# A change to a kernel

A Trainium2 kernel in raw Bass. Each change is traced through the code before it is run; then its result is given, and at the end why.

## The inputs

From the reference program:

~~~python
kernel_name = 'mk_audio_tower_d2_tok_audfeat768_r4_24239d'
~~~

The reference program's inputs, by name, type and shape:

~~~text
x: float32 [4, 64, 750]
L0_tok_w_t3: float32 [1, 4, 3]
L0_tok_b_t3: float32 [1]
L0_tok_w_c3: float32 [1, 4, 3]
L0_tok_b_c3: float32 [1]
L0_tok_w_t5: float32 [1, 4, 5]
L0_tok_b_t5: float32 [1]
L0_tok_w_c5: float32 [1, 4, 5]
L0_tok_b_c5: float32 [1]
L0_tok_w_t7: float32 [1, 4, 7]
L0_tok_b_t7: float32 [1]
L0_tok_w_c7: float32 [1, 4, 7]
L0_tok_b_c7: float32 [1]
L0_attn_Wq: float32 [192, 192]
L0_attn_Wk: float32 [192, 192]
L0_attn_Wv: float32 [192, 192]
L0_attn_Wo: float32 [192, 192]
L0_ffn_norm_w: float32 [192]
L0_ffn_router_w: float32 [8, 192]
L0_ffn_gate_w: float32 [8, 384, 192]
L0_ffn_up_w: float32 [8, 384, 192]
L0_ffn_down_w: float32 [8, 192, 384]
L1_attn_wq: float32 [192, 768]
L1_attn_wk: float32 [192, 768]
L1_attn_wv: float32 [192, 768]
L1_attn_wproj: float32 [768, 192]
L1_attn_bproj: float32 [192]
L1_attn_rk_v: float32 [30, 64]
L1_attn_rk_h: float32 [30, 64]
L1_attn_rv_v: float32 [30, 64]
L1_attn_rv_h: float32 [30, 64]
L1_ffn_Ws: float32 [192, 8]
L1_ffn_bs: float32 [8]
L1_ffn_W1: float32 [8, 192, 768]
L1_ffn_b1: float32 [8, 768]
L1_ffn_W2: float32 [8, 768, 192]
L1_ffn_b2: float32 [8, 192]
~~~

## The kernel

This version passes the check below. Parts that the changes do not touch are left out, as marked.

~~~python
import itertools
import numpy as np
import concourse.bass as bass
from concourse import mybir
from contextlib import ExitStack
F32 = mybir.dt.float32
F32R = mybir.dt.float32r
I32 = mybir.dt.int32
U32 = mybir.dt.uint32
ALU = mybir.AluOpType
ACT = mybir.ActivationFunctionType
AX = mybir.AxisListType
# ... lines 13 to 15 left out
CH, P = 6, 125
NT = B * CH
# ... lines 18 to 60 left out
        at = 3 - width // 2
# ... lines 62 to 72 left out
        self.eng, self.sem, self.n = eng, sem, 0
# ... lines 74 to 88 left out
NE, SLOT = 8, 128
BEHIND = 5
BELOW = 23424
def token_mixer_and_attention(nc, keep, A, h, ident, W4, st, w1, wr, row):
    ctx = ExitStack()
    with ctx:
        def sb(name, shape, dt=F32):
            return ctx.enter_context(nc.sbuf_tensor(name, shape, dt))
        def sem(name):
            return keep.enter_context(nc.semaphore(name))
# ... lines 99 to 134 left out
        S = sb("S", [128, L])
# ... lines 136 to 172 left out
        s_w1, s_wh = [sem(f"s_w1_{e}") for e in range(NE)], sem("s_wh")
# ... lines 174 to 177 left out
        def _(sp):
# ... lines 179 to 197 left out
            def first_weights(e):
                sp.dma_start(w1[:, e, 1, :].bitcast(F32), A["m0_w1"][0:128, e]).then_inc(s_w1[e], 16)
                sp.dma_start(w1[0:64, e, 3, :].bitcast(F32), A["m0_w1"][128:E, e]).then_inc(s_w1[e], 16)
# ... lines 201 to 211 left out
        def _(pool):
# ... lines 213 to 235 left out
            for e in range(BEHIND, NE):
                pool.memset(w1[64:128, e, 3, :].bitcast(F32), 0.0)
            pool.memset(w4[64:128, :, 3, :].bitcast(F32), 0.0).then_inc(s_cst, 1)
            pool.wait_ge(s_cst, 2)
            for j in range(3):
                pool.wait_ge(s_w4hi, j + 1)
                pool.tensor_tensor(w4[:, j, 1, :], raw[:, j, 0, :], w4[:, j, 0, :].bitcast(F32), ALU.subtract
                                   ).then_inc(s_w4lo, 1)
                pool.wait_ge(s_w4lo, 2 * j + 1)
                pool.tensor_tensor(w4[0:64, j, 3, :], raw[0:64, j, 1, :], w4[0:64, j, 2, :].bitcast(F32), ALU.subtract
# ... lines 246 to 248 left out
            pool.tensor_tensor(diag[:], ident[0:D, 0:D].unsqueeze(1).broadcast_to([D, 12, D]),
                               rtc[:, 0, :].unsqueeze(2).broadcast_to([D, 12, D]), ALU.mult).then_inc(s_diag, 1)
# ... lines 251 to 253 left out
            for e in range(BEHIND):
                last = pool.memset(w1[64:128, e, 3, :].bitcast(F32), 0.0)
            last.then_inc(s_cst, 1)
            pool.wait_ge(s_cst, 3)
            for t in range(NT):
# ... lines 259 to 261 left out
                pool.tensor_tensor(hk, hk, hm[:, b, c, :].unsqueeze(2).broadcast_to([P, 3, D]), ALU.add
# ... lines 263 to 398 left out
        def _(act):
# ... lines 400 to 433 left out
            def round_weights(e):
                act.wait_ge(s_w1[e], 32)
                nc.scalar.activation(w1[:, e, 0, :], w1[:, e, 1, :].bitcast(F32), ACT.Copy)
                nc.scalar.activation(w1[64:128, e, 2, :], w1[0:64, e, 3, :].bitcast(F32), ACT.Copy)
                nc.scalar.activation(w1[0:64, e, 2, :], w1[0:64, e, 3, :].bitcast(F32), ACT.Copy).then_inc(s_wh, 1)
# ... lines 439 to 445 left out
            for e in range(BEHIND, NE):
                round_weights(e)
            act.wait_ge(s_basis, 1)
            for k in range(3):
                rows, slot = (slice(0, D), slice(D, 2 * D))[k % 2], k // 2
                last = nc.scalar.activation(vu[rows, slot].rearrange("d b i r -> d (b i) r"),
                                            basis[:, k, :, :].rearrange("d b i -> d (b i)").unsqueeze(2).broadcast_to(
# ... lines 453 to 463 left out
            round_weights(0)
            round_weights(1)
            for b in range(B):
# ... lines 467 to 474 left out
                if b < B - 1:
                    round_weights(b + 2)
# ... lines 477 to 483 left out
        def _(dve):
# ... lines 485 to 488 left out
            def rest_of_weights(e, part):
                dve.wait_ge(s_wh, (e - BEHIND) % NE + 1)
                if part == 0:
                    v.tensor_tensor(w1[:, e, 1, :], w1[:, e, 1, :].bitcast(F32), w1[:, e, 0, :].bitcast(F32),
                                    ALU.subtract)
                else:
                    v.tensor_tensor(w1[0:64, e, 3, :], w1[0:64, e, 3, :].bitcast(F32), w1[0:64, e, 2, :].bitcast(F32),
                                    ALU.subtract)
# ... lines 497 to 501 left out
            v.scalar_tensor_tensor(xc.rearrange("p c b d -> p (c b) d"),
                                   rs[:].rearrange("p b c -> p (b c)").unsqueeze(2).broadcast_to([P, NT, D]), -1.0 / D,
# ... lines 504 to 520 left out
            v.tensor_copy(statT[:, :, 1:4, 0:17], statT[:, :, 0:1, 0:17].broadcast_to([P, CH, 3, 17])).then_inc(s_rep, 1)
# ... lines 522 to 532 left out
            link(v.tensor_tensor(rtc[:, 0, :], rtc[:, 0, :], bm[0:D, 0, :], ALU.subtract))
            v.tensor_tensor(rtc[:, 1, :], rtc[:, 0, :], rtc[:, 0, :], ALU.mult).then_inc(s_usq, 1)
            link(v.tensor_copy(basis[:, :, :, 0], rtc[:, 0, :].rearrange("d (b k) -> d k b", k=3)))
            for k in range(3):
                rows, slot = (slice(0, D), slice(D, 2 * D))[k % 2], k // 2
                for a in range(3):
                    v.tensor_copy(qku[rows, 0, slot, :, 3 * a:3 * a + 3],
                                  basis[:, k, :, a:a + 1].broadcast_to([D, B, 3]))
# ... lines 541 to 543 left out
            for b in range(B):
                last = v.scalar_tensor_tensor(
                    hm[:, b], ps[1][0:P, 36 * (b // 2):36 * (b // 2) + 36].rearrange(
                        "p (c z k) -> p c z k", z=2, k=3)[:, :, b % 2, :], 0.5,
                    bm[0:P, 0, 3 * b:3 * b + 3].unsqueeze(1).broadcast_to([P, CH, 3]), ALU.mult, ALU.add)
# ... lines 549 to 554 left out
            link(v.tensor_tensor(ag, hg, mg.unsqueeze(2).broadcast_to([P, NT, 3]), ALU.subtract))
# ... lines 556 to 559 left out
            link(v.tensor_tensor(rs[:], rs[:], v0[0:P, :].unsqueeze(2).broadcast_to([P, B, CH]), ALU.add))
# ... lines 561 to 568 left out
            def product(out, n, a, src):
                link(v.tensor_tensor(pg[:, :, out:out + n], pg[:, :, 1 + a:2 + a].broadcast_to([P, NT, n]),
# ... lines 571 to 584 left out
            rest_of_weights(5, 0)
# ... lines 586 to 594 left out
            rest_of_weights(5, 1)
            for b in range(B):
# ... lines 597 to 600 left out
                for i in range(3):
                    last = v.tensor_tensor(T3[:, i, :].rearrange("r (h e) -> r h e", e=FEAT),
                                           T2[:, b, :].unsqueeze(2).broadcast_to([NR, H0, FEAT]),
                                           ps[(2, 3, 6)[i]][0:NR, 0:E].rearrange("r (h e) -> r h e", e=FEAT), ALU.mult)
                last.then_inc(s_T3, 1)
                rest_of_weights(one, 0)
                rest_of_weights(one, 1)
                if two is not None:
                    rest_of_weights(two, 0)
# ... lines 610 to 614 left out
                if two is not None:
                    rest_of_weights(two, 1)
# ... lines 617 to 623 left out
            for t in range(NT):
# ... lines 625 to 628 left out
                v.tensor_tensor(yn[:, t % 2, :].rearrange("p (h e) -> p h e", e=FEAT),
                                ps[t % 2][0:P, 0:E].rearrange("p (h e) -> p h e", e=FEAT),
                                rden[:, t % 2, :].unsqueeze(2).broadcast_to([P, H0, FEAT]), ALU.mult).then_inc(s_yn, 1)
                if t >= 2:
                    residual(t - 2)
                if t >= 4:
                    statistics(t - 4)
            residual(NT - 2)
            residual(NT - 1)
            for t in range(NT - 4, NT):
                statistics(t)
            dve.wait_ge(s_one, NT)
SLOT_BITS = SLOT.bit_length() - 1
BF16 = mybir.dt.bfloat16
RING = 4
GROUP = 4
# ... lines 645 to 650 stand in the diff
BHI, BLO = 64, 65
NTOK = NT * P
ROW_PARTS = (slice(0, 112), slice(112, P))
class Moe:
    def __init__(self, name, top, width, gated):
        self.name, self.top, self.width, self.gated = name, top, width, gated
        self.tiles = (NT * P * top - NE) // SLOT + NE
        self.turns = (self.tiles - 2) // RING
        self.rest = self.tiles - RING * self.turns
        assert 2 <= self.rest
        self.cols = 2 * width if gated else width
        self.kc = width // 128
        self.wide = E if gated else 2 * E
# ... lines 664 to 670 left out
def moe(nc, keep, A, h, ident, cfg, out, st=None, w1=None, wr=None, row=None, room=None, share=None, Y=None,
        s_back=None, mv=None, rstd=None, X=None):
    name, top, S, turns, rest = cfg.name, cfg.top, cfg.tiles, cfg.turns, cfg.rest
    ctx = ExitStack()
    with ctx:
        def sb(n, shape, dt=F32):
            return ctx.enter_context(nc.sbuf_tensor(f"{name}_{n}", shape, dt))
        def sem(n):
            return keep.enter_context(nc.semaphore(f"{name}_{n}"))
        if not cfg.gated:
            sb("w1_room", [128, NE, 4, cfg.cols], F32R)
            wr, row = sb("wr", [96, 2, 32]), sb("row", [P, NE])
        w2 = sb("w2", [128, NE, cfg.kc, E])
        b2 = None if cfg.gated else sb("b2", [128, NE, E])
        n = sb("n", [P, NT, E]) if cfg.gated else None
        with ExitStack() as late:
            lane1 = late.enter_context(nc.sbuf_tensor(f"{name}_lane1", [P, top, NT, SLOT], BF16))
            xg = late.enter_context(nc.sbuf_tensor(f"{name}_xg", [SLOT, RING, cfg.wide], F32))
            y = late.enter_context(nc.sbuf_tensor(f"{name}_y", [SLOT, RING, E], F32))
            hres = None if cfg.gated else late.enter_context(nc.sbuf_tensor(f"{name}_hres", [SLOT, RING, E], F32))
        xn = sb("xn", [P, NT, E])
        if not cfg.gated:
# ... lines 693 to 699 stand in the diff
        warm = sb("warm", [1, 1])
        iott = sb("iott", [P, S], BF16)
        iotl = sb("iotl", [P, SLOT], BF16)
        padrow = sb("padrow", [128, S])
        who = sb("who", [128, 3, S])
        take = sb("take", [128, RING * (turns + 2)], U32)
        give = sb("give", [128, S], U32)
        rows = sb("rows", [128, RING, 2], U32)
        known = st is not None
        if not known:
            st = sb("st", [P, NT, 6])
        if cfg.gated:
            mv, rstd = sb("mv", [P, NT, 2]), sb("rstd", [P, NT])
# ... lines 713 to 716 left out
        left = sb("left", [P, NT, NE]) if top == 2 else None
        tmp = sb("tmp", [P, NT, NE])
        oh = sb("oh", [P, top, NT, NE])
        msk = sb("msk", [P, NT, NE])
        pe_ = share if cfg.gated else sb("pe", [P, top, NT])
# ... lines 722 to 736 left out
        posf = sb("posf", [P, top, NT])
# ... lines 738 to 740 left out
        xB = None if cfg.gated else sb("xB", [128, 2, SLOT], F32R)
        part = None if cfg.gated else sb("part", [P, PARTS, NT], BF16)
        prob = None if cfg.gated else sb("prob", [128, S])
        tile0 = None if cfg.gated else sb("tile0", [P, top, NT, S], BF16)
        with ExitStack() as first:
            xnT = first.enter_context(nc.sbuf_tensor(f"{name}_xnT", [96, 2 * GROUP, 2, P], F32))
            lgT = first.enter_context(nc.sbuf_tensor(f"{name}_lgT", [128, NT // GROUP, P], F32))
            bias_hi, bias_lo = (None if cfg.gated else first.enter_context(
                nc.sbuf_tensor(f"{name}_bias_{x}", [NE, cfg.cols], F32R)) for x in ("hi", "lo"))
        with ExitStack() as early:
            def table(n, shape, dt):
                return early.enter_context(nc.sbuf_tensor(f"{name}_{n}", shape, dt))
            tile0 = table("tile0", [P, top, NT, S], BF16) if cfg.gated else tile0
            tile1 = table("tile1", [P, top, NT, 2, S], BF16)
        xT = sb("xT", [128, 2, 3, SLOT], F32R)
        act_g = sb("act_g", [SLOT, cfg.width]) if cfg.gated else None
        hid = sb("hid", [SLOT, cfg.width])
        with ExitStack() as early:
            tileP = None if cfg.gated else early.enter_context(
                nc.sbuf_tensor(f"{name}_tileP", [P, NT, PARTS, S], BF16))
# ... lines 761 to 763 left out
        if Y is None:
            Y = nc.dram_tensor(f"{name}_Y", (top * NTOK + (S + RING) * SLOT, E), F32, kind="Internal").ap()
        psX = ctx.enter_context(nc.psum_tensor(f"{name}_psX", [128, 512], F32))
        psG = [ctx.enter_context(nc.psum_tensor(f"{name}_psG{i}", [128, 2, 512], F32)) for i in range(2)]
        nH = cfg.width // 384
        psH = ctx.enter_context(nc.psum_tensor(f"{name}_psH", [128, nH, 512], F32))
        psY = ctx.enter_context(nc.psum_tensor(f"{name}_psY", [128, 512], F32))
        spare = ctx.enter_context(nc.psum_tensor(f"{name}_spare", [128, 512], F32)) if cfg.gated else psH[:, 1]
        s_in = [sem(f"in{j}") for j in range(RING)]
        s_st = [sem(f"st{j}") for j in range(RING)]
        s_w, s_r, s_z, s_X, s_cst = sem("w"), sem("r"), sem("z"), sem("X"), sem("cst")
        s_v, s_ln, s_sd, s_n = sem("v"), sem("ln"), sem("sd"), sem("n")
        s_xn, s_na, s_wt = (sem(k) if cfg.gated else None for k in ("xn", "na", "wt"))
        s_rt, s_rc, s_lg, s_ls, s_ex, s_m, s_rank, s_pos = (sem(k) for k in (
# ... lines 778 to 785 stand in the diff
            "xt", "xc", "gu", "sg", "h", "ht", "hc", "c", "y"))
        s_part, s_prob, s_b2, s_hr, s_wbr = (None if cfg.gated else sem(k) for k in ("part", "prob", "b2", "hr", "wbr"))
        stored = 16 * len(ROW_PARTS) * (B if cfg.gated else B + 1)
        block = ctx.enter_context(nc.Block())
        @block.sync
        def _(sp):
            if not cfg.gated:
                sp.dma_start(wr[:], A[f"{name}_wr"]).then_inc(s_r, 16)
                sp.dma_start(row[:], A[f"{name}_row"].partition_broadcast(P)).then_inc(s_r, 16)
                sp.dma_start(bias_lo[:].bitcast(F32), A[f"{name}_b1"]).then_inc(s_wb, 16)
                for e in range(LOADED, NE):
                    sp.dma_start(w1[:, e, 1, :].bitcast(F32), A[f"{name}_w1"][0:128, e]).then_inc(s_w1[e], 16)
                    sp.dma_start(w1[0:64, e, 3, :].bitcast(F32), A[f"{name}_w1"][128:E, e]).then_inc(s_w1[e], 16)
            def store(tokens, b, to):
# ... lines 800 to 807 left out
            if not cfg.gated:
# ... lines 809 to 811 left out
                for row_, part in ((BHI, bias_hi), (BLO, bias_lo)):
                    sp.dma_start(w1[row_:row_ + 1, :, 3, :].bitcast(F32), part[:].bitcast(F32)).then_inc(s_wbr, 16)
# ... lines 814 to 821 left out
        def _(pool):
# ... lines 823 to 828 left out
            pool.iota(iot128[:], pattern=[[SLOT, NT]], base=0, channel_multiplier=0,
# ... lines 830 to 832 left out
            pool.iota(iotl[:], pattern=[[1, SLOT]], base=0, channel_multiplier=0,
                      allow_small_or_imprecise_dtypes=True)
            pool.iota(num_p[:], pattern=[[0, 1]], base=1, channel_multiplier=1, allow_small_or_imprecise_dtypes=True)
            pool.iota(num_2[:], pattern=[[0, 1]], base=1 + SLOT, channel_multiplier=1,
# ... lines 837 to 839 left out
            pool.iota(padrow[:], pattern=[[SLOT, S]], base=top * NTOK + 1, channel_multiplier=1,
# ... lines 841 to 850 left out
            for j in range(RING):
                row0 = top * NTOK + (S + j) * SLOT
                pool.dma_start(Y[row0:row0 + SLOT, :], zero[:]).then_inc(s_st[j], 16)
            keep.clear_old(pool)
            def gather(j, wanted):
                pool.indirect_dma_start(out=xg[:, j, :], out_offset=None, in_=X,
                                        in_offset=bass.IndirectOffsetOnAxis(ap=wanted, axis=0)
                                        ).then_inc(s_in[j], 16)
            def scatter(j):
                if out is None:
                    pool.indirect_dma_start(
                        out=Y, out_offset=bass.IndirectOffsetOnAxis(ap=rows[:, j, 1:2], axis=0),
                        in_=y[:, j, :], in_offset=None).then_inc(s_st[j], 16)
                else:
                    pool.indirect_dma_start(
# ... lines 866 to 872 stand in the diff
            pool.wait_ge(s_pos, 2)
            with pool.Fori(0, turns) as i:
                for j in range(RING):
                    if cfg.gated:
                        pool.wait_ge(s_xt, RING * i + (j + 1))
                    else:
                        pool.wait_ge(s_hr, RING * i + (j + 1))
                    pool.wait_ge(s_st[j], 16 * i + 16)
                    pool.tensor_copy(rows[:, j, 0:1], take[:, bass.ds(RING * i + (RING + j), 1)]).then_inc(s_col, 1)
                    pool.tensor_copy(rows[:, j, 1:2], give[:, bass.ds(RING * i + j, 1)]).then_inc(s_col, 1)
                    pool.wait_ge(s_col, 2 * RING * i + (2 * j + 2))
                    pool.sem_inc(s_turn, 1)
                    gather(j, rows[:, j, 0:1])
# ... lines 886 to 899 left out
        def _(pe):
# ... lines 901 to 936 left out
            logits(NT // GROUP - 1)
            logits_back(NT // GROUP - 2)
            logits_back(NT // GROUP - 1)
            keep_running(ahead_of["rank"])
            pe.wait_ge(s_m, 1)
            pe.wait_ge(s_cst, 1)
            mm = msk[:].rearrange("p t e -> p (t e)")
            nc.tensor.matmul(psG[0][0:P, 0, 0:NT * NE], tri[:], mm, start=True, stop=True)
            nc.tensor.matmul(psG[0][:, 1, 0:NT * NE], ones[0:P, 0:128], mm, start=True, stop=True).then_inc(s_rank, 1)
            keep_running(ahead_of["list"])
            pe.wait_ge(s_who, 1)
            for k in range(top):
                for t in range(NT):
# ... lines 950 to 956 stand in the diff
                                            tile1[:, k, t, :, :].rearrange("p n s -> p (n s)"),
                                            start=(k == 0 and t == 0), stop=(k == top - 1 and t == NT - 1))
            last.then_inc(s_rank, 1)
            def to_columns(buf):
                nc.tensor.transpose(psX[:, 0:SLOT], xg[:, buf, 0:128], ident[:])
                last = nc.tensor.transpose(psX[0:64, SLOT:2 * SLOT], xg[:, buf, 128:E], ident[:])
                last.then_inc(s_xt, 1)
            def first_products(buf, e, order=FIRST):
                half = cfg.cols // 2
# ... lines 966 to 972 stand in the diff
                        last = nc.tensor.matmul(psG[buf][:, g, 0:half], tokens,
                                                w1[0:rows_, bass.ds(e, 1), k, g * half:(g + 1) * half].rearrange(
                                                    "d o f -> d (o f)"),
                                                start=(x == 0), stop=(x == len(FIRST) - 1))
                    last.then_inc(s_gu, 1)
            def probabilities():
                pe.wait_ge(s_part, 1)
                for t in range(NT):
                    last = nc.tensor.matmul(psY[:, 256:256 + PARTS * S], lane1[:, 0, t, :],
                                            tileP[:, t, :, :].rearrange("p n s -> p (n s)"),
                                            start=(t == 0), stop=(t == NT - 1))
                last.then_inc(s_prob, 1)
            for j in range(2):
                keep_running(ahead_of["second" if j else "gather"])
                pe.wait_ge(s_in[j], 16)
                if j:
                    pe.wait_ge(s_xc, 1)
                to_columns(j)
            pe.wait_ge(s_xc, 1)
            pe.wait_ge(s_eid, 1)
            if cfg.gated:
# ... lines 994 to 1000 stand in the diff
            owner = [nc.tensor.alloc_register(f"{name}_owner{j}") for j in range(2)]
            nc.tensor.reg_load(owner[0], eid[0:1, 0:1])
            first_products(0, nc.tensor.snap(owner[0], min_val=0, max_val=NE - 1), FIRST if cfg.gated else ROUNDED_FIRST)
            if not cfg.gated:
                keep_running(ahead_of["shares"])
                probabilities()
                pe.wait_ge(s_w, 16 * (NE + 1))
            def turn(i, count, ahead):
                for j in range(count):
                    if j < ahead:
                        pe.wait_ge(s_in[(j + 2) % RING], 16 * i + 16 * (1 + (j + 2) // RING))
                        pe.wait_ge(s_xc, RING * i + (j + 2))
                        to_columns((j + 2) % RING)
# ... lines 1014 to 1035 left out
        def _(act):
# ... lines 1037 to 1051 left out
            def round_weights(e):
                if e >= LOADED:
                    act.wait_ge(s_w1[e], 32)
                nc.scalar.activation(w1[:, e, 0, :], w1[:, e, 1, :].bitcast(F32), ACT.Copy)
                nc.scalar.activation(w1[64:128, e, 2, :], w1[0:64, e, 3, :].bitcast(F32), ACT.Copy)
                nc.scalar.activation(w1[0:64, e, 2, :], w1[0:64, e, 3, :].bitcast(F32), ACT.Copy).then_inc(s_wh, 1)
# ... lines 1058 to 1060 left out
                    act.wait_ge(s_lt, t // GROUP - 1)
                nc.scalar.activation(xnT[:, t % (2 * GROUP), :, :].rearrange("d k p -> d (k p)"),
                                     psG[t % 2][0:96, t // 2 % 2, 0:2 * P], ACT.Copy).then_inc(s_rc, 1)
            def logits_out(g):
                act.wait_ge(s_lt, g + 1)
                nc.scalar.activation(lgT[:, g, :], (psY, psX)[g % 2][:, 0:P], ACT.Copy).then_inc(s_lc, 1)
            for t in range(NT):
                turned(t)
                if t % GROUP == GROUP - 1 and t >= 2 * GROUP - 1:
                    logits_out(t // GROUP - 1)
                if cfg.gated:
                    if t % 2 and t + 5 < NT:
                        normalise(t + 5)
                else:
# ... lines 1075 to 1089 stand in the diff
            if not cfg.gated:
                for e in range(SOON + 1, NE):
                    round_weights(e)
            if cfg.gated:
                act.wait_ge(s_num, 1)
                for t in range(NT):
                    nc.scalar.activation(tile1[:, :, t, 1, :], tile0[:, :, t, :], ACT.Copy, scale=float(t)
                                         ).then_inc(s_wt, 1)
            def columns(buf):
                nc.scalar.activation(xT[:, buf, 0, :], psX[:, 0:SLOT], ACT.Copy)
                if not cfg.gated:
                    nc.scalar.activation(xB[0:64, buf, :], psX[0:64, SLOT:2 * SLOT], ACT.Copy)
                nc.scalar.activation(xT[0:64, buf, 2, :], psX[0:64, SLOT:2 * SLOT], ACT.Copy).then_inc(s_xh, 1)
# ... lines 1103 to 1111 left out
                    else:
                        act.wait_ge(s_gu, 2 * RING * i + (2 * j + 2))
                        act.wait_ge(s_ht, RING * i + (j + 1))
                        nc.scalar.activation(hid[:].rearrange("p (a f) -> p a f", a=2), psG[j % 2][:, :, 0:384],
                                             ACT.Gelu).then_inc(s_h, 1)
                    if j < ahead:
                        act.wait_ge(s_xt, RING * i + (j + 3))
                        columns(j % 2)
            with act.Fori(0, turns) as i:
                turn(i, RING, RING)
            turn(turns, rest, rest - 2)
        @block.vector
        def _(dve):
# ... lines 1125 to 1131 stand in the diff
                                       w1[0:64, e, 2, :].bitcast(F32), ALU.mult, ALU.subtract).then_inc(s_wl, 1)
            def rest_of_tokens(i, j):
                dve.wait_ge(s_xh, RING * i + (j + 1))
                v.tensor_tensor(xT[:, j % 2, 1, :], psX[:, 0:SLOT], xT[:, j % 2, 0, :].bitcast(F32), ALU.subtract)
                v.tensor_tensor(xT[64:128, j % 2, 2, :], psX[0:64, SLOT:2 * SLOT],
                                xT[0:64, j % 2, 2, :].bitcast(F32), ALU.subtract).then_inc(s_xc, 1)
                if not cfg.gated:
                    v.tensor_copy(hres[:, j % RING, :], xg[:, j % RING, E:2 * E]).then_inc(s_hr, 1)
            def normalise(t):
                v.tensor_scalar(n[:, t, :], h[:, t, :], mv[:, t, 0:1], rstd[:, t:t + 1], ALU.subtract,
                                ALU.mult).then_inc(s_n, 1)
            if cfg.gated:
                for t in range(NT):
# ... lines 1145 to 1166 left out
            else:
# ... lines 1168 to 1177 left out
                    v.tensor_scalar(rstd[:, b * CH:(b + 1) * CH], mv[:, b * CH:(b + 1) * CH, 1], EPS, None, ALU.add
                                    ).then_inc(s_ln, 1)
                for b in range(B):
                    if b == 1:
                        statistics(B - 1)
                    if b == 2:
                        spread(B - 1)
                    if b == B - 1:
                        dve.wait_ge(s_sd, 1)
                        link(v.reciprocal(rstd[:, b * CH:(b + 1) * CH], rstd[:, b * CH:(b + 1) * CH]))
                    for t in range(b * CH, (b + 1) * CH):
                        normalise(t)
                dve.wait_ge(s_wb, 17)
# ... lines 1191 to 1198 stand in the diff
            for bank, lo, hi in ((psH[0:P, 0], 0, 4 * GROUP), (psY[0:P], 4 * GROUP, NT)):
                lps = bank[:, 0:32 * (hi - lo)].rearrange("p (t x) -> p t x", x=32)[:, :, 0:NE]
                if cfg.gated:
                    link(v.tensor_copy(lg[:, lo:hi, :], lps))
                else:
                    link(v.tensor_tensor(lg[:, lo:hi, :], lps, row[:].unsqueeze(1).broadcast_to([P, hi - lo, NE]),
                                         ALU.add))
            link(v.tensor_reduce(lm[:], lg[:], AX.X, ALU.max))
            v.tensor_tensor(lg[:], lg[:], lm[:].unsqueeze(2).broadcast_to([P, NT, NE]), ALU.subtract).then_inc(s_ls, 1)
            dve.wait_ge(s_ex, 1)
            pr = lg
            dve.wait_ge(s_z, 2)
            for k in range(top):
                link(v.tensor_reduce(pe_[:, k, :], pr[:], AX.X, ALU.max))
                link(v.tensor_tensor(tmp[:], pr[:], pe_[:, k, :].unsqueeze(2).broadcast_to([P, NT, NE]), ALU.is_equal))
                link(v.scalar_tensor_tensor(tmp[:].rearrange("p t e -> p (t e)"), tmp[:].rearrange("p t e -> p (t e)"),
                                            -float(NE), iotx[:].rearrange("p t e -> p (t e)"), ALU.mult, ALU.add))
                link(v.tensor_reduce(idx[:], tmp[:], AX.X, ALU.min))
                link(v.tensor_tensor(oh[:, k, :, :], tmp[:], idx[:].unsqueeze(2).broadcast_to([P, NT, NE]),
                                     ALU.is_equal))
                if k + 1 < top:
                    link(v.scalar_tensor_tensor(left[:].rearrange("p t e -> p (t e)"),
                                                oh[:, k, :, :].rearrange("p t e -> p (t e)"), -2.0,
                                                lg[:].rearrange("p t e -> p (t e)"), ALU.mult, ALU.add))
                    pr = left
            if top == 2:
# ... lines 1225 to 1231 stand in the diff
            link(v.tensor_tensor_scan(inc[:].rearrange(flat), ones[:], tot[:].rearrange(flat), 0.0, ALU.mult, ALU.add))
            link(v.tensor_tensor(exc[:], inc[:], tot[:], ALU.subtract))
            link(v.tensor_tensor(cnt[:], inc[:, :, NT - 1], exc[:, :, 0], ALU.subtract))
            link(v.tensor_tensor(big[:], cnt[:].unsqueeze(2).broadcast_to([128, NE, NT]),
                                 iot128[:].unsqueeze(1).broadcast_to([128, NE, NT]), ALU.is_gt))
            link(v.tensor_reduce(nt_[:], big[:], AX.X, ALU.add))
            link(v.tensor_tensor_scan(cum[:], ones[:, 0:NE], nt_[:], 0.0, ALU.mult, ALU.add))
            link(v.tensor_tensor(cnt[:], cum[:], nt_[:], ALU.subtract))
            link(v.scalar_tensor_tensor(cnt[:], cnt[:], float(SLOT), exc[:, :, 0], ALU.mult, ALU.subtract))
            link(v.tensor_tensor(exc[:], exc[:], cnt[:].unsqueeze(2).broadcast_to([128, NE, NT]), ALU.add))
            link(v.tensor_tensor(pos, exc[0:P].rearrange("p e t -> p t e"),
                                 psG[0][0:P, 0, 0:NT * NE].rearrange("p (t e) -> p t e", e=NE), ALU.add))
            for k in range(top):
                link(v.tensor_tensor(tmp[:], pos, oh[:, k], ALU.mult))
                link(v.tensor_reduce(posf[:, k, :], tmp[:], AX.X, ALU.add))
            shape = [P, top * NT, S]
            link(v.tensor_copy(posi[:, 0], posf[:]))
# ... lines 1249 to 1255 stand in the diff
            dve.wait_ge(s_num, 1)
            for k in range(top):
                last = v.tensor_scalar(tile1[:, k, :, 0, :], tile0[:, k], (num_p, num_2)[k][:], None, ALU.mult)
            if cfg.gated:
                last.then_inc(s_who, 1)
            else:
# ... lines 1262 to 1271 stand in the diff
                                     cum[0:1, :].unsqueeze(1).broadcast_to([1, S + 2, NE]), ALU.is_ge))
                link(v.tensor_reduce(eidf[:], ecmp[:], AX.X, ALU.add))
                link(v.tensor_scalar(eidf[:], eidf[:], float(NE - 1), None, ALU.min))
                v.tensor_copy(eid[:], eidf[:]).then_inc(s_eid, 1)
            if not cfg.gated:
                owners()
            dve.wait_ge(s_rank, 2)
            link(v.tensor_copy(who[:, 2, :], psY[:, 0:S]))
            if top == 2:
                link(v.tensor_scalar(who[:, 1, :], who[:, 2, :], float(SLOT), float(NTOK - SLOT), ALU.is_gt, ALU.mult))
                link(v.tensor_tensor(who[:, 2, :], who[:, 2, :], who[:, 1, :], ALU.add))
            link(v.scalar_tensor_tensor(who[:, 0, :], psY[:, S:2 * S], float(P), who[:, 2, :], ALU.mult, ALU.add))
            link(v.tensor_scalar(who[:, 1, :], who[:, 0, :], 0.0, None, ALU.is_equal))
            link(v.tensor_tensor(who[:, 2, :], who[:, 0, :], who[:, 1, :], ALU.add))
            if top == 2:
# ... lines 1287 to 1295 left out
            def divided():
                link(v.tensor_reduce(lm[:], lg[:], AX.X, ALU.add))
                link(v.reciprocal(lm[:], lm[:]))
                for k in range(top):
                    link(v.tensor_tensor(pe_[:, k, :], pe_[:, k, :], lm[:], ALU.mult))
            def normal_added(b):
                at_ = slice(b * CH, (b + 1) * CH)
                v.tensor_tensor(h[:, at_, :], h[:, at_, :], n[:, at_, :], ALU.add)
            if cfg.gated:
                owners()
                normal_added(0)
                normal_added(1)
                rest_of_tokens(0, 0)
                normal_added(2)
                rest_of_tokens(0, 1)
# ... lines 1311 to 1318 stand in the diff
                divided()
            if not cfg.gated:
                for x in range(PARTS):
                    link(v.tensor_copy(part[:, x, :], pe_[:, 0, :] if x == 0 else lm[:]))
                    if x + 1 < PARTS:
                        link(v.tensor_tensor(lm[:], pe_[:, 0, :] if x == 0 else lm[:], part[:, x, :], ALU.subtract))
                dve.wait_ge(s_wbr, 32)
                v.tensor_tensor(tileP[:], tile0[:, 0].unsqueeze(2).broadcast_to([P, NT, PARTS, S]),
                                part[:].rearrange("p x t -> p t x").unsqueeze(3).broadcast_to([P, NT, PARTS, S]),
                                ALU.mult).then_inc(s_part, 1)
            v.sem_inc(s_h, 1)
            v.sem_inc(s_hc, 1)
            v.sem_inc(s_y, 1)
            def gated_hidden(i, j):
# ... lines 1333 to 1424 left out
def relative_inputs(f):
    def rows(table, n, g):
        at = np.zeros(n, int) if g is None else np.clip(np.arange(n) - g, -REACH, REACH) + REACH + 1
# ... lines 1428 to 1460 left out
    out["bp"] = f["L1_attn_bproj"]
    return {"a1_" + k: v for k, v in out.items()}
class Room:
    def __init__(self, nc, sb):
# ... lines 1465 to 1468 left out
        bp = sb("bp", [P, E])
# ... lines 1470 to 1498 left out
        self.all = (wq, wkv, wp, rqv, rqh, rv, bp, qhi, qlo, khi, klo, work, pairs, outs, turning, vhi, vlo, hn, PT, Phi, Plo, nb, rdb, dcol, oh, ohT, st, rstd, mv_, mean, nmx, mrow, by_column)
def window_attention(nc, keep, A, h, ident, W4, room, share, Y0, s_back, mv1, rstd1, w11, X1):
    ctx = ExitStack()
    with ctx:
        def sem(n):
            return keep.enter_context(nc.semaphore(f"a1_{n}"))
        (wq, wkv, wp, rqv, rqh, rv, bp, qhi, qlo, khi, klo, work, pairs, outs, turning, vhi, vlo, hn, PT, Phi, Plo, nb, rdb, dcol, oh, ohT, st, rstd, mv_, mean, nmx, mrow, by_column) = room.all
# ... lines 1506 to 1509 left out
        s_bp = sem("bp")
# ... lines 1511 to 1568 left out
        def _(sp):
# ... lines 1570 to 1579 left out
            sp.dma_start(bp[:], A["a1_bp"].partition_broadcast(P)).then_inc(s_bpw, 16)
# ... lines 1581 to 1586 left out
            def turn(i, last_batch):
                wait = waiter(sp, i)
                for half in range(2):
# ... lines 1590 to 1613 left out
                    if half and last_batch:
# ... lines 1615 to 1618 left out
                        for e in range(LOADED):
# ... lines 1620 to 1647 left out
        def _(pool):
# ... lines 1649 to 1659 left out
            def queries_rest(i, half):
                wait = waiter(pool, i)
                for u in range(half * HG, half * HG + HG):
# ... lines 1663 to 1665 left out
                    pool.tensor_tensor(qlo[0:ONE, u % HG % QLO, :], work[0:ONE, u % HG, 0:L],
                                       qhi[0:ONE, u % HG, :].bitcast(F32), ALU.subtract
# ... lines 1668 to 2058 left out
        def _(act):
# ... lines 2060 to 2194 left out
            def turn(i, last_batch):
# ... lines 2196 to 2203 left out
                if last_batch:
# ... lines 2205 to 2208 left out
                    act.wait_ge(s_next, 32 * LOADED + 16 * len(ROW_PARTS) * (B - 1))
# ... lines 2210 to 2240 left out
        def _(dve):
# ... lines 2242 to 2274 left out
            def normalise(i, c):
                t = i * CH + c
                v.tensor_scalar(nb[:, c, :], h[:, bass.ds(t, 1), :].rearrange("p o e -> p (o e)"),
                                mean[:, bass.ds(t, 1)], rstd[:, bass.ds(t, 1)], ALU.subtract,
                                ALU.mult).then_inc(sg["tokens_normal"], 1)
            def split_tokens(i, g):
                waiter(dve, i)("columns_rounded", g + 1)
                at = slice(2 * g * P, 2 * (g + 1) * P)
                if g == 0:
                    v.tensor_tensor(hn[:, 1, L:L + 1], psM[:, 0, 0:1], hn[:, 0, L:L + 1].bitcast(F32), ALU.subtract)
                    v.tensor_tensor(hn[64:128, 2, L:L + 1], psM[0:64, 0, 2 * P:2 * P + 1],
                                    hn[0:64, 2, L:L + 1].bitcast(F32), ALU.subtract)
                v.tensor_tensor(hn[:, 1, at], psM[:, g % 2, 0:2 * P], hn[:, 0, at].bitcast(F32), ALU.subtract)
                v.tensor_tensor(hn[64:128, 2, at], psM[0:64, g % 2, 2 * P:4 * P], hn[0:64, 2, at].bitcast(F32),
                                ALU.subtract).then_inc(sg["columns_ready"], 1)
            def add_bias(i):
                waiter(dve, i)("tokens_normal", CH)
                hb = h[:, bass.ds(i * CH, CH), :]
                v.tensor_tensor(hb, hb, bp[:].unsqueeze(1).broadcast_to([P, CH, E]), ALU.add).then_inc(s_bp, 1)
            def keys_part(i, half, n):
                waiter(dve, i)("khi_ready", half * 6 + n + 1)
                pr, a = n // 2, n % 2
                for par in range(2):
                    to = slice(a * HALF, (a + 1) * HALF)
                    last = v.tensor_tensor(klo[0:64, 2 * pr + par, to], psM[64 * par:64 * par + 64, a, a:a + HALF],
                                           khi[0:64, 2 * pr + par, to].bitcast(F32), ALU.subtract)
# ... lines 2301 to 2342 left out
            def boundary(old, new):
                def values_rest(c):
# ... lines 2345 to 2348 left out
                    v.tensor_tensor(vlo[:, c, :, :],
                                    (psO, psS[1])[c > 1][0:P, c % 2, 0:HG * HD].rearrange("p (h d) -> p h d", d=HD),
                                    vhi[:, c, :, 0:64].bitcast(F32), ALU.subtract).then_inc(sg["vlo_ready"], 1)
# ... lines 2352 to 2360 left out
                def update(c):
# ... lines 2362 to 2365 left out
                    if c == 0:
                        dve.wait_ge(s_bp, i + 1)
# ... lines 2368 to 2410 left out
            def words(i, half, last_batch):
# ... lines 2412 to 2425 left out
                for x in range(HG * CH):
# ... lines 2427 to 2436 left out
                    v.tensor_tensor(Plo[:, wd % 2, :], PT[:, wd % 2, :], Phi[:, wd % 2, :].bitcast(F32),
                                    ALU.subtract).then_inc(sg["exp_rest"], 1)
# ... lines 2439 to 2456 left out
            def turn(i, last_batch):
# ... lines 2458 to 2464 left out
                if last_batch:
# ... lines 2466 to 2471 left out
                    v.scalar_tensor_tensor(w11[:, 0, 1, :], w11[:, 0, 1, :].bitcast(F32), 1.0,
                                           w11[:, 0, 0, :].bitcast(F32), ALU.mult, ALU.subtract)
                    v.scalar_tensor_tensor(w11[0:64, 0, 3, :], w11[0:64, 0, 3, :].bitcast(F32), 1.0,
                                           w11[0:64, 0, 2, :].bitcast(F32), ALU.mult, ALU.subtract)
# ... lines 2476 to 2521 left out
def build(nc, A, out):
    ctx = ExitStack()
    with ctx:
        h = ctx.enter_context(nc.sbuf_tensor("h", [P, NT, E], F32))
        ident = ctx.enter_context(nc.sbuf_tensor("ident", [128, 128], F32))
        late = ctx.enter_context(nc.sbuf_tensor("late", [P, 3 * NT], F32))
        share = late[:, 0:MOE0.top * NT].rearrange("p (k t) -> p k t", k=MOE0.top)
# ... lines 2529 to 2532 left out
        with ExitStack() as early:
            s_back = [ctx.enter_context(nc.semaphore(f"back{b}")) for b in range(B)]
            Y0 = nc.dram_tensor("m0_Y", (MOE0.top * NTOK + (MOE0.tiles + RING) * SLOT, E), F32, kind="Internal").ap()
# ... lines 2536 to 2540 left out
            with ExitStack() as top:
                below = top.enter_context(nc.sbuf_tensor("below", [128, BELOW], F32))
                w10 = top.enter_context(nc.sbuf_tensor("m0_w1", [128, NE, 4, MOE0.cols], F32R))
# ... lines 2544 to 2553 left out
        moe(nc, last, A, h, ident, MOE1, out, w1=w11, mv=mv1, rstd=rstd1, X=X1)
# ... lines 2555 to 2569 left out
~~~

## The check

Each version is built for the chip and then run in the instruction-level simulator with its race detector on. The run must end, and the outputs must be finite and agree with the reference within bounds. A version can fail by a data race, a semaphore race, a deadlock, NaN or inf, wrong values, a read of memory that it has not written, or a refusal by the build. The simulator fills memory that was never written with NaN and refuses most reads of bytes that still belong to an earlier tile.

## Change 1, to the kernel above

~~~diff
--- before.py
+++ after.py
@@ -645,6 +645,7 @@
 SOON = 2
 LOADED = 2
 LANES = 12
+POOL_LANES = 16
 PARTS = 3
 FIRST = ((0, 0), (0, 1), (1, 0), (2, 2), (2, 3))
 ROUNDED_FIRST = ((0, 0), (1, 0), (2, 2), (0, 1), (2, 3))
@@ -693,7 +694,7 @@
             n = xn
         posi = sb("posi", [P, 2, top, NT], I32)
         at = sb("at", [P, top, NT], BF16)
-        lane = sb("lane", [P, top, NT], BF16)
+        lane = sb("lane", [P, top, NT])
         num_p = sb("num_p", [P, 1])
         num_2 = sb("num_2", [P, 1])
         num_t = sb("num_t", [P, NT], BF16)
@@ -778,8 +779,10 @@
             "rt", "rc", "lg", "ls", "ex", "m", "rank", "pos"))
         s_eid, s_num, s_b, s_who = sem("eid"), sem("num"), sem("b"), sem("who")
         s_lt, s_lc = sem("lt"), sem("lc")
+        s_lane, s_bp = sem("lane"), sem("bp")
         s_col, s_turn = sem("col"), sem("turn")
         s_w1 = {} if cfg.gated else {e: sem(f"w1_{e}") for e in range(LOADED, NE)}
+        s_wph, s_wpl = (None if cfg.gated else sem(k) for k in ("wph", "wpl"))
         s_wb, s_wh, s_wl, s_xo = (None if cfg.gated else sem(k) for k in ("wb", "wh", "wl", "xo"))
         s_xh = sem("xh")
         s_xt, s_xc, s_gu, s_sg, s_h, s_ht, s_hc, s_c, s_y = (sem(k) for k in (
@@ -866,7 +869,35 @@
                         out=out.rearrange("b l e -> (b l) e"),
                         out_offset=bass.IndirectOffsetOnAxis(ap=rows[:, j, 1:2], axis=0),
                         in_=y[:, j, :], in_offset=None, bounds_check=NTOK - 1, oob_is_err=False).then_inc(s_st[j], 16)
+            def round_weights(e):
+                if e >= LOADED:
+                    pool.wait_ge(s_w1[e], 32)
+                pool.tensor_copy(w1[:, e, 0, :], w1[:, e, 1, :].bitcast(F32))
+                pool.tensor_copy(w1[64:128, e, 2, :], w1[0:64, e, 3, :].bitcast(F32))
+                pool.tensor_copy(w1[0:64, e, 2, :], w1[0:64, e, 3, :].bitcast(F32)).then_inc(s_wph, 1)
+            def rest_of_weights(e):
+                if e <= SOON:
+                    pool.wait_ge(s_wph, e)
+                else:
+                    pool.wait_ge(s_wh, e + 1 - SOON)
+                pool.tensor_tensor(w1[:, e, 1, :], w1[:, e, 1, :].bitcast(F32), w1[:, e, 0, :].bitcast(F32),
+                                   ALU.subtract)
+                pool.tensor_tensor(w1[0:64, e, 3, :], w1[0:64, e, 3, :].bitcast(F32), w1[0:64, e, 2, :].bitcast(F32),
+                                   ALU.subtract).then_inc(s_wpl, 1)
+            if not cfg.gated:
+                for e in range(1, SOON + 1):
+                    round_weights(e)
+                    rest_of_weights(e)
+                rest_of_weights(SOON + 1)
             pool.wait_ge(s_X, stored)
+            if not cfg.gated:
+                pool.wait_ge(s_lane, 1)
+                for k in range(top):
+                    for t in range(POOL_LANES, NT):
+                        pool.tensor_scalar(lane1[:, k, t, :], iotl[:], lane[:, k, t:t + 1], None, ALU.is_equal
+                                           ).then_inc(s_bp, 1)
+            if not cfg.gated:
+                rest_of_weights(SOON + 2)
             pool.wait_ge(s_pos, 1)
             for j in range(RING):
                 gather(j, take[:, j:j + 1])
@@ -950,7 +981,10 @@
                     if t % LANES == 0:
                         if k or t:
                             keep_running(ahead_of["sums"])
-                        pe.wait_ge(s_b, (k * NT + t) // LANES + 1)
+                    if t < POOL_LANES if not cfg.gated else True:
+                        pe.wait_ge(s_b, (POOL_LANES if not cfg.gated else NT) * k + t + 1)
+                    else:
+                        pe.wait_ge(s_bp, (NT - POOL_LANES) * k + t - POOL_LANES + 1)
                     if k == 0 and cfg.gated:
                         pe.wait_ge(s_wt, t + 1)
                     last = nc.tensor.matmul(psY[:, 0:2 * S], lane1[:, k, t, :],
@@ -966,7 +1000,8 @@
                 for g in range(2):
                     for x, (m, k) in enumerate(order):
                         if order is ROUNDED_FIRST and k == 1 and g == 0:
-                            pe.wait_ge(s_wl, NE)
+                            pe.wait_ge(s_wl, NE - SOON - 2)
+                            pe.wait_ge(s_wpl, SOON + 2)
                         tokens, rows_ = xT[:, buf, m, :], 128
                         if k == 3 and not cfg.gated:
                             tokens, rows_ = xB[0:BLO + 1, buf, :], BLO + 1
@@ -994,7 +1029,8 @@
                 pe.wait_ge(s_w, 16 * NE)
             else:
                 pe.wait_ge(s_wbr, 32)
-                pe.wait_ge(s_wh, NE)
+                pe.wait_ge(s_wh, NE - SOON)
+                pe.wait_ge(s_wph, SOON)
                 pe.wait_ge(s_xo, 1)
             pe.sem_inc(s_ht, 1)
             pe.sem_inc(s_c, 1)
@@ -1075,15 +1111,11 @@
                     if t == CH - 1:
                         act.wait_ge(s_wb, 16)
                         nc.scalar.activation(bias_hi[:], bias_lo[:].bitcast(F32), ACT.Copy).then_inc(s_wb, 1)
-                    if t % CH == CH - 1 and 0 < t // CH < SOON:
-                        round_weights(t // CH)
                     if t == CH - 1:
                         roots(B - 1)
                         act.sem_inc(s_wh, 1)
                         nc.scalar.activation(warm[:], ident[0:1, 0:1], ACT.Exp)
             logits_out(NT // GROUP - 1)
-            if not cfg.gated:
-                round_weights(SOON)
             act.wait_ge(s_ls, 1)
             nc.scalar.activation(lg[:], lg[:], ACT.Exp).then_inc(s_ex, 1)
             nc.scalar.activation(warm[:], ident[0:1, 0:1], ACT.Silu if cfg.gated else ACT.Gelu)
@@ -1125,7 +1157,7 @@
             v = nc.vector
             link = Chain(dve, s_v)
             def rest_of_weights(e):
-                dve.wait_ge(s_wh, e + 1)
+                dve.wait_ge(s_wh, e + 1 - SOON)
                 v.scalar_tensor_tensor(w1[:, e, 1, :], w1[:, e, 1, :].bitcast(F32), 1.0, w1[:, e, 0, :].bitcast(F32),
                                        ALU.mult, ALU.subtract)
                 v.scalar_tensor_tensor(w1[0:64, e, 3, :], w1[0:64, e, 3, :].bitcast(F32), 1.0,
@@ -1191,8 +1223,6 @@
                 v.tensor_tensor(bias_lo[:], bias_lo[:].bitcast(F32), bias_hi[:].bitcast(F32), ALU.subtract
                                 ).then_inc(s_wb, 1)
                 v.sem_inc(s_wl, 1)
-                for e in range(1, SOON):
-                    rest_of_weights(e)
             dve.wait_ge(s_lg, NT // GROUP)
             if not cfg.gated:
                 dve.wait_ge(s_r, 32)
@@ -1225,7 +1255,6 @@
                 v.tensor_tensor(msk[:], oh[:, 0], oh[:, 1], ALU.add).then_inc(s_m, 1)
             else:
                 v.tensor_copy(msk[:], oh[:, 0]).then_inc(s_m, 1)
-                rest_of_weights(SOON)
             dve.wait_ge(s_rank, 1)
             flat = "p e t -> p (e t)"
             link(v.tensor_copy(tot[:], psG[0][:, 1, 0:NT * NE].rearrange("p (t e) -> p e t", e=NE)))
@@ -1249,7 +1278,7 @@
             link(v.tensor_scalar(posi[:, 1], posi[:, 0], SLOT_BITS, None, ALU.logical_shift_right))
             link(v.tensor_scalar(posi[:, 0], posi[:, 0], SLOT - 1, None, ALU.bitwise_and))
             link(v.tensor_copy(at[:], posi[:, 1]))
-            link(v.tensor_copy(lane[:], posi[:, 0]))
+            v.tensor_copy(lane[:], posi[:, 0]).then_inc(s_lane, 1)
             v.tensor_tensor(tile0[:].rearrange("p k t s -> p (k t) s"),
                             at[:].rearrange("p k t -> p (k t)").unsqueeze(2).broadcast_to(shape),
                             iott[:].unsqueeze(1).broadcast_to(shape), ALU.is_equal).then_inc(s_num, 1)
@@ -1262,10 +1291,10 @@
                 v.tensor_tensor(tile1[:, 0, :, 1, :], tile0[:, 0], num_t[:].unsqueeze(2).broadcast_to([P, NT, S]),
                                 ALU.mult).then_inc(s_who, 1)
             dve.wait_ge(s_X, stored)
+            dve.wait_ge(s_lane, 1)
             for k in range(top):
-                for t in range(0, NT, LANES):
-                    v.tensor_tensor(lane1[:, k, t:t + LANES], iotl[:].unsqueeze(1).broadcast_to([P, LANES, SLOT]),
-                                    lane[:, k, t:t + LANES].unsqueeze(2).broadcast_to([P, LANES, SLOT]), ALU.is_equal
+                for t in range(POOL_LANES if not cfg.gated else NT):
+                    v.tensor_scalar(lane1[:, k, t, :], iotl[:], lane[:, k, t:t + 1], None, ALU.is_equal
                                     ).then_inc(s_b, 1)
             def owners():
                 link(v.tensor_tensor(ecmp[:], iots[:].unsqueeze(2).broadcast_to([1, S + 2, NE]),
@@ -1311,8 +1340,8 @@
                 divided()
                 normal_added(3)
             else:
-                for e in range(SOON + 1, NE):
-                    if e == NE - 2:
+                for e in range(SOON + 3, NE):
+                    if e == NE - 1:
                         rest_of_tokens(0, 0)
                     rest_of_weights(e)
                 rest_of_tokens(0, 1)
~~~

### Trace

1. Hunks in order.
- a. New constant `POOL_LANES = 16`.
- b. `lane` changes from BF16 to F32, shape [P, top, NT].
- c. New semaphores `s_lane`, `s_bp`.
- d. New semaphores `s_wph`, `s_wpl`, non-gated only.
- e. Pool gains `round_weights` and `rest_of_weights` on `w1` (e = 1, 2 both; e = 3, 4 rest only) and writes `lane1[:, k, 16:NT]`; it touches `s_w1`, `s_wph`, `s_wh`, `s_wpl`, `s_lane`, `s_bp`.
- f. PE waits per t on `s_b` or `s_bp`.
- g. PE `first_products` waits `s_wl >= NE - SOON - 2` and `s_wpl >= SOON + 2`.
- h. PE waits `s_wh >= NE - SOON` and `s_wph >= SOON`.
- i. ACT loses `round_weights(1)` and `round_weights(2)`.
- j. DVE `rest_of_weights` waits `e + 1 - SOON`.
- k, l. DVE loses `rest_of_weights(1)` and `rest_of_weights(2)`.
- m. The `lane` copy leaves `link` and increments `s_lane`.
- n. DVE waits `s_lane` and writes `lane1` one t at a time.
- o. DVE rest loop runs e = 5..7; `rest_of_tokens(0, 0)` moves before e = 7.

2. Constants. NE = 8, SOON = 2, LOADED = 2, CH = 6. `normal_added(0..3)` and the bank split at `4 * GROUP` = 16 with LANES = 12 dividing NT fit B = 4, NT = 24. The non-gated layer has top = 1, since its `msk` is a copy of `oh[:, 0]`.

3. `s_wh` counts. ACT gives 1 by `act.sem_inc(s_wh, 1)`, standing for expert 0, then e = 3..7 give values 2..6. A wait for e is e − 1: e = 3 waits 2, e = 4 waits 3, e = 5 waits 4, e = 7 waits 6. Each value is the one that the third activation of that expert posts. PE waits 6, the total. All increments come from ACT in its strict FIFO order, so each value has one meaning.

4. `s_wl`, `s_wpl`, `s_wph`. `s_wl`: `v.sem_inc(s_wl, 1)` plus e = 5, 6, 7 makes 4, and PE waits 8 − 2 − 2 = 4. `s_wpl`: e = 1, 2, 3, 4 make 4, and PE waits 4. `s_wph`: e = 1, 2 make 2; Pool waits 1, then 2; PE waits 2. Every total is reached.

5. `s_b`, `s_bp`. Non-gated: DVE writes t = 0..15 and posts 1..16; PE waits t + 1. Pool writes t = 16..23 and posts 1..8; PE at t = 16 waits 1 and at t = 23 waits 8. Gated: DVE posts 48; PE waits 24k + t + 1, which is 1 at (0, 0), 25 at (1, 0), 48 at (1, 23). The slices of `lane1` are disjoint between engines.

6. `lane` and `iotl` readers. Both DVE and Pool wait `s_lane >= 1`, posted by the copy itself, so the pointer scalar is complete before use. The dropped `link` also guarded nothing else: `at` keeps its own link, and `tile0` does not read `lane`. `lane1` lives in the closed `late` scope, so it shares bytes with `xn`; Pool writes it after `pool.wait_ge(s_X, stored)` and after `s_lane`, the same guard DVE has. `iotl` is written by `pool.iota` and is now read on Pool. Is there a wait on the iota's completion? The Pool lines 841 to 850 and the increment that covers the iotas are left out. A chain exists if DVE waits on that increment before `s_lane`: `dve.wait_ge(s_z, 2)` precedes it, but what posts `s_z` is not printed.

7. Can Pool's new waits form a cycle? Pool waits `s_w1[2] >= 32`, posted by two SP loads issued early. It then waits `s_wh >= 2` before `s_X`. That needs ACT's `round_weights(3)`, after `act.wait_ge(s_ls, 1)` and Exp, which need DVE's logits and PE's. None of the printed lines on that path waits for Pool work placed after this point. `s_lane` needs `s_rank`, `s_m`, `s_cst`, all posted before or off Pool. `rest_of_weights(4)` waits `s_wh >= 3`, ACT only. The gathers follow `s_pos`. No cycle shows.

8. Who wrote `w1[:, 1]` before Pool reads it? e = 1 < LOADED has no wait; the data comes from the previous phase's SP loop `for e in range(LOADED)`, with `act.wait_ge(s_next, ...)` there. Ordering to Pool depends on the block boundary, whose lines are left out. For e = 2, `pool.wait_ge(s_w1[e], 32)` orders both loads.

9. Neighbours inside Pool's `round_weights`. Copy 1 writes slot 0 and reads slot 1; copy 2 writes rows 64:128 of slot 2; copy 3 writes rows 0:64 of slot 2. No two overlap in a write. The increment is on copy 3 only. `rest_of_weights(e)` waits `s_wph >= e` and then reads slot 0, overwrites slot 1, and overwrites rows 0:64 of slot 3, which copies 2 and 3 read. Does copy 3's completion cover copies 1 and 2? The Trainium skill, "GPSIMD Engine Reference", states that an instruction completes when all eight cores are done, and TensorE's page calls GPSIMD strict FIFO per Q7 core. Each core has therefore finished its share of copies 1 and 2 when copy 3 completes, and the wait closes it. The two subtractions touch slots 0/1 and slots 2/3, which are disjoint.

10. Legality of the new Pool operands. All are in SBUF, so the PSUM ban does not bite. F32R outputs from `pool.tensor_tensor` have their rounded form in `w4` and `qlo`, with equal start partitions on both inputs here too. The new form is `pool.tensor_copy(w1[64:128, e, 2, :], w1[0:64, e, 3, :].bitcast(F32))`: input on partitions 0..63, output on 64..127. The same skill page says core k owns partitions 16k..16k+15 for ordinary compute and that each core works on its own partitions for elementwise ops. The input belongs to cores 0..3 and the output to cores 4..7. The page also warns of a Pool instruction reading partitions that a different core wrote, which allows that input and output partitions can differ. Whether the builder refuses this shift, the Trainium skill does not say. Likewise it does not say whether `tensor_scalar` with `is_equal`, a pointer scalar and a BF16 output is accepted on Pool. Both stay open.

11. Bias rows. SP writes rows 64 and 65 of slot 3 for all experts; Pool touches only rows 0:64 of slot 3. No overlap. PE still waits `s_wbr >= 32`.

12. Removed blocks. ACT's `round_weights(2)` took `act.wait_ge(s_w1[2], 32)` with it; ACT no longer touches expert 2. DVE's removed calls took `s_wh >= 2` and `>= 3`. These ordered DVE after ACT's `sem_inc` following `roots(B - 1)`; `rstd` has its own `dve.wait_ge(s_sd, 1)`. DVE's later `s_ex` wait covers ACT's work up to Exp.

13. Values and space. Both subtraction forms compute slot 1 − slot 0, equal to `x * 1.0 − y`. Lane values 0..127 are exact in F32 and BF16. `lane` grows by 96 bytes per partition in the gated layer and 48 in the other; a total cannot be formed. Four semaphores or fewer are added per layer.

14. Weighing. The counts all agree, no cycle appears, and every printed read has a writer ordered before it. No fault is certain from the printed lines. The open points are a refusal of the partition-shifting Pool copy or of the Pool `is_equal`, then the unseen ordering of `iotl` and of expert 1's load. The riskiest new access that is printed in full is Pool's overwrite of `w1[0:64, e, 3, :]`, closed by `pool.wait_ge(s_wph, e)`. The forecast is a pass, with a refusal by the build as the likeliest alternative.

Verdict before the run: it passes the check (chance of passing: 57 in 100).

### Result

The version failed with a data race.

~~~text
RaceCondition: Serialization hazard (Pool instruction with Q7 core 4 writing SBUF partitions 64-79 then Pool instruction with Q7 core 0 writing SBUF partitions 64-79): the earlier instruction is Pool instruction #465 and engine Pool is only synchronized with Pool instructions through #460 when the current instruction issues; two Q7 cores both reading, or both writing, the same 16 SBUF partitions at the same time can corrupt data and hang the Pool engine (seen on trn2 hardware). Make the Pool engine wait for the earlier instruction's completion before it issues the current one.
Earlier instruction:
I-11762 :  PL TensorCopy out=[dt.float32r@m1_w1_ahead_set+3072:[[24576, 128], [1, 768]]] in=[dt.float32@m1_w1_ahead_set+3840:[[24576, 128], [1, 768]]] 
Current instruction:
I-11763 :  PL TensorCopy out=[dt.float32r@m1_w1_ahead_set+1577472:[[24576, 64], [1, 768]]] in=[dt.float32@m1_w1_ahead_set+5376:[[24576, 64], [1, 768]]] 
~~~

## Trying a fix

The message names the first two copies of Pool's `round_weights(1)`. The earlier one, #465, writes at +3072, expert 1's slot 0, over 128 partitions, so core 4 takes 64-79. The current one writes at +1577472 = 64 * 24576 + 4608, slot 2 from partition 64; cores count from that start, so core 0 takes 64-79. Pool is synchronized only through #460, and no wait stands between. Disjoint bytes do not help: the hazard is per partition group. The change's move of these copies from ACT to `pool.tensor_copy` set it off. The first copy must post its completion and Pool must wait for it. Swapping the copies only reverses the clash. `round_weights(2)` repeats it and shares the cure; the existing `s_wph` wait protects the subtractions afterwards.

~~~diff
--- before.py
+++ after.py
@@ -873,10 +873,11 @@
                 if e >= LOADED:
                     pool.wait_ge(s_w1[e], 32)
-                pool.tensor_copy(w1[:, e, 0, :], w1[:, e, 1, :].bitcast(F32))
+                pool.tensor_copy(w1[:, e, 0, :], w1[:, e, 1, :].bitcast(F32)).then_inc(s_wph, 1)
+                pool.wait_ge(s_wph, 2 * e - 1)
                 pool.tensor_copy(w1[64:128, e, 2, :], w1[0:64, e, 3, :].bitcast(F32))
                 pool.tensor_copy(w1[0:64, e, 2, :], w1[0:64, e, 3, :].bitcast(F32)).then_inc(s_wph, 1)
             def rest_of_weights(e):
                 if e <= SOON:
-                    pool.wait_ge(s_wph, e)
+                    pool.wait_ge(s_wph, 2 * e)
                 else:
                     pool.wait_ge(s_wh, e + 1 - SOON)
@@ -1031,5 +1032,5 @@
                 pe.wait_ge(s_wbr, 32)
                 pe.wait_ge(s_wh, NE - SOON)
-                pe.wait_ge(s_wph, SOON)
+                pe.wait_ge(s_wph, 2 * SOON)
                 pe.wait_ge(s_xo, 1)
             pe.sem_inc(s_ht, 1)
~~~

Pool now waits for 1 and 3 after the full-height copies, and for 2 and 4 before the subtractions; PE waits for the total, 4. Each later increment is issued after the wait before it, so the counts stay unambiguous, and no wait needs another engine. No semaphore or space is added. The remaining risk is a fault hidden behind the first, in the `lane1` comparisons on Pool or the left-out lines; a pass is more likely. Chance of passing: 80 in 100.

The patched version passed the check.

The run bears out the missing wait between copies 1 and 2, and the patch cures it; it was not run on a chip. "The first copy must post its completion" is too narrow: placing copy 3 second and waiting on its post would also cover copy 1, though untried. "no wait needs another engine" holds for Pool's waits only: PE's wait for 4 needs Pool's posts. Given up is the cores' overlap across copies 1 and 2. No run tested the changed counts of `rest_of_weights` and PE alone.

## Why change 1 failed

Two Q7 cores must not both read, or both write, the same 16 partitions at once; the message states the rule. The old kernel ran these copies on ACT, which has no Q7 cores. On trn2, such meetings have been seen to corrupt data and hang the engine, as the message says; whether the cores meet depends on timing, and this version was not run on a chip.

The trace in hindsight. Step 9 went wrong in what it drew from "No two overlap in a write.", which is itself true of the bytes. It compared bytes only and assumed that disjoint slots make adjacent Pool instructions safe. It tested the wait after copy 3, not the gap between copies 1 and 2.

Step 10 came near the deciding fact: "The input belongs to cores 0..3 and the output to cores 4..7." That is false: the cores are counted from each operand's start partition, so cores 0..3 handle both the input and the output. The step treated the shift only as a possible refusal by the build, although the page it cited warns that Pool order is no barrier between cores.

The semaphore counts of steps 3 to 5 hold. Step 14 was wrong to name Pool's overwrite of `w1[0:64, e, 3, :]` as the riskiest printed access: the shifted copy, also printed in full, was the one at fault. Its open points (the shifted copy, Pool `is_equal`, `iotl`, expert 1's load) are all in the patched version too, so none failed the check there; of these the patch touches only the order of the shifted copy, which now stands behind a wait.

To carry over. When an instruction is moved to Pool, list per 16-partition group which Q7 core reads it and which writes it, counting the cores from each operand's start partition, in that instruction and in the Pool instructions around it that no wait for the earlier one's completion separates from it. Where two different cores both read, or both write, one group, check that Pool waits for the earlier instruction's completion before it issues the later one, even if the bytes are disjoint.
